# A change to a kernel

A Trainium2 kernel in raw Bass. Each change is traced through the code before it is run; then its result is given, and at the end why.

## The inputs

The reference program's inputs, by name, type and shape:

~~~text
x: float32 [16, 64, 256]
ctx_512: float32 [16, 64, 64]
L0_xattn_Wq: float32 [2048, 256]
L0_xattn_w_kc_q: float32 [16, 128, 192]
L0_xattn_w_kc_kv: float32 [16, 128, 64]
L0_xattn_W_qr: float32 [16, 192, 64]
L0_xattn_W_kr: float32 [16, 64, 64]
L0_xattn_Wo: float32 [256, 2048]
L0_ffn_router_w: float32 [16, 256]
L0_ffn_expert_bias: float32 [16]
L0_ffn_gate_proj: float32 [16, 256, 224]
L0_ffn_up_proj: float32 [16, 256, 224]
L0_ffn_down_proj: float32 [16, 224, 256]
~~~

## The kernel

This version passes the check below. Parts that the changes do not touch are left out, as marked.

~~~python
import math
from contextlib import ExitStack
import numpy as np
import concourse.bass as bass
from concourse import mybir
F32 = mybir.dt.float32
F16 = mybir.dt.float16
I32 = mybir.dt.int32
U32 = mybir.dt.uint32
ALU = mybir.AluOpType
ACT = mybir.ActivationFunctionType
AX = mybir.AxisListType
P = 128
B, S, D = 16, 64, 256
L, DC = 64, 64
H, K, CQ, R = 16, 128, 192, 64
E, F, TOPK = 16, 224, 4
T = B * S // P
IC = D // P
FH = F // 2
NP = H // 2
EPS = 1e-5
HALVES = (slice(0, 64), slice(64, 128))
XR = D + E + 1
CAP = B * S + P
ROWS = E * CAP
PH = 8
SEEN = 5
NT = (B * S * TOPK + PH * P - E) // P + E
UN = 8
BEHIND = 2
XB = 3
SURE = B * S * TOPK // P // UN
CH = 4
NG = -(-(NT + 1) // UN)
NOWHERE = 8192
C_IDN, C_ROPE_C, C_ROPE_S, C_HALF, C_IOTA, C_STEP, C_UPTO, C_G, C_GP, C_FLOOR, C_BASE, C_TRC, C_TRI, C_END = (
    int(v) for v in np.cumsum([0, P, DC, DC, 2, E, E * T, E * E, 1, 1, E, E, E, P]))
def build(nc, x, ctxd, const, wqrp, wkrb, kcqT_a, kcqp_b, wq, kckv, woT, rwT, bias, wgu, wd, out):
    with ExitStack() as es:
        def sb(name, shape, dt=F32):
            return es.enter_context(nc.sbuf_tensor(name, shape, dt))
        def sem(name):
            return es.enter_context(nc.semaphore(name))
        X = sb("X", [P, T, D])
        XNF = sb("XNF", [P, UN * XR])
        XN = XNF[:, 0:T * D].rearrange("p (t i) -> p t i", t=T)
        XNT = sb("XNT", [P, IC, T * P])
        KVD = sb("KVD", [P, B, DC])
        CN = sb("CN", [P, C_END])
        IDN = CN[:, C_IDN:C_IDN + P]
        RC = CN[:, C_ROPE_C:C_ROPE_C + DC]
        RS = CN[:, C_ROPE_S:C_ROPE_S + DC]
        HALF = CN[:, C_HALF:C_HALF + 2]
        IOTA = CN[:, C_IOTA:C_IOTA + E]
        STEP = CN[:, C_STEP:C_STEP + E * T].rearrange("p (e t) -> p e t", e=E)
        UPTO = CN[:, C_UPTO:C_UPTO + E * E].rearrange("p (e f) -> p e f", e=E)
        GCOL = CN[:, C_G:C_G + 1]
        GROW = CN[:, C_GP:C_GP + 1]
        FLOOR = CN[:, C_FLOOR:C_FLOOR + E]
        BASE = CN[:, C_BASE:C_BASE + E]
        TRC = CN[:, C_TRC:C_TRC + E]
        KR = sb("KR", [P, B, DC])
        KVT = sb("KVT", [P, B, L])
        QREG = sb("QREG", [P, H * CQ])
        WQR = QREG[:, NP * CQ:].rearrange("p (q c) -> p q c", q=NP)
        WKR = sb("WKR", [P, NP, P])
        WORK = sb("WORK", [P, 2 * H * K])
        KCA = WORK[:, 0:H * K].rearrange("p (h k) -> p h k", h=H)
        KCB = WORK[:, H * K:H * K + NP * K].rearrange("p (q k) -> p q k", q=NP)
        KT1 = WORK[:, H * K + NP * K:].rearrange("p (b d) -> p b d", d=DC)
        STAGE = sb("STAGE", [P, 2 * H * D])
        WQ = STAGE[:, 0:H * D].rearrange("p (h i) -> p h i", h=H)
        WO = STAGE[:, H * D:].rearrange("p (h i) -> p h i", h=H)
        WD = STAGE[0:FH, :].rearrange("p (e c i) -> p e c i", e=E, c=2)
        KCKV = sb("KCKV", [P, H, DC])
        CA = sb("CA", [P, H, DC])
        CB = sb("CB", [P, NP, 2, DC])
        EK = sb("EK", [P, H, DC])
        M = sb("M", [P, IC, H, DC])
        N = sb("N", [P, NP, D])
        GQ = QREG[:, 0:NP * P].rearrange("p (q n) -> p q n", q=NP)
        PR = WORK[:, 0:1024].rearrange("p (b q l) -> p b q l", b=2, q=NP)
        PT = WORK[:, 1024:2048].rearrange("p (b n) -> p b n", b=2)
        CT = WORK[:, 2048:3072].rearrange("p (q n) -> p q n", q=NP)
        NM = sb("NM", [P, 2, NP])
        SM = sb("SM", [P, 2, NP])
        RI = sb("RI", [P, 2, NP])
        ST6 = sb("ST6", [P, T, 6])
        MV = sb("MV", [P, T, 2])
        VE = sb("VE", [P, T])
        RSTD = sb("RSTD", [P, T])
# ... lines 93 to 96 left out
        MH = sb("MH", [P, 1])
        XE = sb("XE", [P, XB, XR])
        PADR = sb("PADR", [P, XR])
        XN2C = sb("XN2C", [P, IC, P])
        RW = sb("RW", [P, IC, E])
        BI = sb("BI", [P, E])
        LG = sb("LG", [P, E])
# ... lines 104 to 109 left out
        NAT = sb("NAT", [P, TOPK])
        S4 = sb("S4", [P, 1])
        R4 = sb("R4", [P, 1])
        OH = sb("OH", [P, TOPK, E])
        OW = sb("OW", [P, TOPK, E])
        OR = sb("OR", [P, TOPK, E])
        MT = sb("MT", [P, E], F16)
        TRI = sb("TRI", [P, P], F16)
        ONES = sb("ONES", [P, P], F16)
        RUN = sb("RUN", [P, E])
        RK = sb("RK", [P, E])
        PLACE = sb("PLACE", [P, XB, TOPK], I32)
        CMP = sb("CMP", [P, E, T])
        TE = sb("TE", [P, E])
        TR = sb("TR", [P, E])
        CUM = sb("CUM", [P, E, E])
        CS = sb("CS", [P, E])
        CI = sb("CI", [P, E])
        FL = sb("FL", [P, 3, E])
        EG = sb("EG", [P, 3])
        QE = sb("QE", [P, E])
        DQ = sb("DQ", [P, E])
        EXPG = sb("EXPG", [P, 1])
        NEXT = sb("NEXT", [P, 1])
        FROM = sb("FROM", [P, 1])
        BACK = sb("BACK", [P, P])
        MASK = sb("MASK", [P, P])
        DUMMY = sb("DUMMY", [P, 1])
        TAB = sb("TAB", [1, P], I32)
        TABR = sb("TABR", [1, P], I32)
        IDX = sb("IDX", [P, UN], U32)
        XG = XNF[:, :].rearrange("p (u i) -> p u i", u=UN)
        XGT = XNT[:, 0, 0:2 * IC * P].rearrange("p (t c n) -> p t c n", t=2, c=IC)
        YW = WORK[:, 0:UN * D].rearrange("p (u i) -> p u i", u=UN)
        WC = sb("WC", [P, UN])
        ZERO = sb("ZERO", [P, D])
        SUMA = M[:, :, :, :].rearrange("p c h d -> p (c h d)").rearrange("p (c i) -> p c i", c=CH)
        SUMB = N[:, :, :].rearrange("p q i -> p (q i)").rearrange("p (c i) -> p c i", c=CH)
        WGU = sb("WGU", [P, E, IC, 2 * F])
        SG = WORK[:, 3072:3072 + 2 * F].rearrange("p (b f) -> p b f", b=2)
        AC = WORK[:, 3584:3584 + 2 * F].rearrange("p (b f) -> p b f", b=2)
        ACT_T = CA[0:FH, :, :].rearrange("p h d -> p (h d)")[:, 0:4 * P].rearrange("p (b c n) -> p b c n", b=2, c=2)
        bank = [es.enter_context(nc.psum_tensor(f"bank{i}", [P, 512], F32)) for i in range(8)]
        ld = {n: sem(f"ld_{n}") for n in ("x0", "x1", "kv", "const", "qr0", "qr1", "kc0", "kc1", "wq0", "wq1", "wq2", "wq3",
                                          "kckv", "wo0", "wo1", "router", "wgu", "wd")}
        setup = sem("setup")
        ln_stats, ln_aggr, ln_eps, ln_rstd, ln_done = (sem(n) for n in ("ln_stats", "ln_aggr", "ln_eps", "ln_rstd", "ln_done"))
        ropa, ropc = sem("rope_products"), sem("rope_done")
        xt_done, xt_evac = sem("xt_done"), sem("xt_evac")
        kvt_done, kvt_evac = sem("kvt_done"), sem("kvt_evac")
        cb_zero, c_done, c_evac = sem("cb_zero"), sem("c_done"), sem("c_evac")
        ek_done, ek_evac = sem("ek_done"), sem("ek_evac")
        m_done, m_evac = sem("m_done"), sem("m_evac")
        n_done, n_evac = sem("n_done"), sem("n_evac")
# ... lines 164 to 167 left out
        ctx_done, ctx_evac = sem("ctx_done"), sem("ctx_evac")
# ... lines 169 to 178 left out
        casts, mt_done, rk_done, rk = sem("casts"), sem("mt_done"), sem("rk_done"), sem("rank_step")
# ... lines 180 to 187 left out
        rows = nc.dram_tensor("rows", (ROWS + P, XR), F32, kind="Internal").ap()
        odd = nc.dram_tensor("odd", (B * S, D), F32, kind="Internal").ap()
# ... lines 190 to 193 left out
        def no_tile(t):
            return isinstance(t, int) and not 0 <= t < T
# ... lines 196 to 202 left out
        def experts(engine, g, n, least=0, most=E - 1):
# ... lines 204 to 209 left out
        def positive(n):
            return not isinstance(n, int) or n > 0
# ... lines 212 to 215 left out
        def _(sp):
            def part(dst, src, g, n):
                h = slice(n * g, n * g + n)
                return sp.dma_start(dst[:, h, :], src[:, h, :])
            for g in range(2):
                part(WQR, wqrp, g, 4).then_inc(ld[f"qr{g}"], 16)
            for g in range(2):
                part(KCA, kcqT_a, g, 8).then_inc(ld[f"kc{g}"], 16)
                part(KCB, kcqp_b, g, 4).then_inc(ld[f"kc{g}"], 16)
            for g in range(4):
                part(WQ, wq, g, 4).then_inc(ld[f"wq{g}"], 16)
            sp.dma_start(KCKV[:, :, :], kckv).then_inc(ld["kckv"], 16)
            for g in range(2):
                part(WO, woT, g, 8).then_inc(ld[f"wo{g}"], 16)
            sp.dma_start(RW[:, :, :], rwT).then_inc(ld["router"], 16)
            sp.dma_start(BI[:, :], bias).then_inc(ld["router"], 16)
            sp.wait_ge(setup, 5)
            sp.dma_start(rows[0:ROWS, :].rearrange("(e c) i -> c e i", c=CAP)[0:P, :, :],
                         PADR[:, :].unsqueeze(1).to_broadcast([P, E, XR])).then_inc(padded, 16)
            sp.dma_start(rows[ROWS:ROWS + P, :], PADR[:, :]).then_inc(padded, 16)
            sp.dma_start(WGU[:, :, :, :], wgu).then_inc(ld["wgu"], 16)
            sp.wait_ge(m_done, 4)
            sp.wait_ge(n_done, 4)
            sp.dma_start(WD, wd).then_inc(ld["wd"], 16)
            sp.wait_ge(setup, 2)
            sp.dma_start(odd.rearrange("(t p) i -> p t i", p=P), ZERO[:, :].unsqueeze(1).to_broadcast([P, T, D])).then_inc(zeroed, 16)
            def store(t):
                sp.wait_ge(x1_done, t + 1)
# ... lines 244 to 289 left out
        def _(gp):
            gp.memset(ZERO[:, :], 0.0).then_inc(setup, 1)
            gp.memset(MH[:, :], -0.5).then_inc(setup, 1)
            gp.memset(CB[:, :, :, :], 0.0).then_inc(cb_zero, 1)
            gp.memset(NAT[:, :], math.e).then_inc(setup, 1)
            gp.memset(PADR[:, 0:D + E], 0.0).then_inc(setup, 1)
            gp.memset(PADR[:, D + E:XR], float(NOWHERE)).then_inc(setup, 1)
            gp.wait_ge(setup, 2)
            for u in range(2):
                gp.wait_ge(ln_eps, u + 1)
                h = slice(T // 2 * u, T // 2 * (u + 1))
                gp.tensor_tensor(RSTD[:, h], VE[:, h], MH[:, :].to_broadcast([P, T // 2]), ALU.pow).then_inc(ln_rstd, 1)
            gp.wait_ge(ld["kv"], 16)
            gp.wait_ge(ld["const"], 16)
            hd = DC // 2
            for lo in (0, hd):
                src = hd - lo
                gp.tensor_tensor(KT1[:, :, lo:lo + hd], KVD[:, :, src:src + hd],
                                 RS[:, lo:lo + hd].unsqueeze(1).to_broadcast([P, B, hd]), ALU.mult).then_inc(ropa, 1)
            gp.wait_ge(ropc, 1)
            def rstd2(t):
                if no_tile(t):
                    return
                gp.wait_ge(l2_eps, t + 1)
                gp.tensor_tensor(RSTD2[:, :], VE2[:, :], MH[:, :], ALU.pow).then_inc(l2_rstd, 1)
            def top(t):
                if no_tile(t):
# ... lines 317 to 319 left out
                if positive(t):
                    gp.wait_ge(xtra, 4 * t)
                gp.tensor_tensor(X4[:, :], NAT[:, :], D4[:, :], ALU.pow).then_inc(top_exp, 1)
            def place(t, ks=range(TOPK)):
                if no_tile(t):
# ... lines 325 to 372 left out
        def _(act):
            def evac(dst, src):
                return act.activation(dst, src, ACT.Copy)
            def part(dst, src, g, n):
                h = slice(n * g, n * g + n)
                return act.dma_start(dst[:, h, :], src[:, h, :])
            for g in range(2):
                part(WKR, wkrb, g, 4).then_inc(ld[f"qr{g}"], 16)
            for g in range(2):
                part(X, x, g, 4).then_inc(ld[f"x{g}"], 16)
            act.dma_start(CN[:, :], const).then_inc(ld["const"], 16)
            act.dma_start(KVD[:, :, :], ctxd).then_inc(ld["kv"], 16)
            def rotated(g):
                act.wait_ge(c_done, g + 1)
                evac(CA[:, 4 * g:4 * g + 4, :], bank[g][:, 0:256].rearrange("p (h d) -> p h d", h=4)).then_inc(c_evac, 1)
                act.wait_ge(cb_zero, 1)
                for u, lo in enumerate(HALVES):
                    evac(CB[lo, 2 * g:2 * g + 2, u, :],
                         bank[g][lo, 2 * P:2 * P + 2 * DC].rearrange("p (q d) -> p q d", q=2)).then_inc(c_evac, 1)
            def compressed(g):
                act.wait_ge(ek_done, g + 1)
                evac(EK[:, 4 * g:4 * g + 4, :],
                     bank[4 + g][:, 0:256].rearrange("p (h d) -> p h d", h=4)).then_inc(ek_evac, 1)
            def absorbed(g):
                act.wait_ge(m_done, g + 1)
                evac(M[:, :, 4 * g:4 * g + 4, :],
                     bank[g][:, :].rearrange("p (c h d) -> p c h d", c=IC, h=4)).then_inc(m_evac, 1)
            def inputs(g):
                act.wait_ge(xt_done, g + 1)
                evac(XNT[:, :, 2 * g * P:(2 * g + 2) * P],
                     bank[4 + g][:, :].rearrange("p (c n) -> p c n", c=IC)).then_inc(xt_evac, 1)
            for g in range(4):
                rotated(g)
            for g in range(4):
                compressed(g)
            for g in range(4):
                absorbed(g)
                inputs(g)
            act.wait_ge(setup, 2)
            def queries(t, g):
                if no_tile(t):
                    return
                act.wait_ge(g_done, 2 * t + g + 1)
                if positive(t):
                    act.wait_ge(s_done, 2 * t)
                evac(GQ[:, 4 * g:4 * g + 4, :], bank[g][:, :].rearrange("p (q n) -> p q n", q=4)).then_inc(g_evac, 1)
            def exp(t, b):
                if no_tile(t):
                    return
                act.wait_ge(max_done, 2 * t + b + 1)
                if positive(t):
                    act.wait_ge(pt_done, 2 * t + b - 1)
                for q in range(NP):
                    to = q if b == 0 else q ^ 1
                    act.activation(PR[:, b, to, :], bank[2 + b][:, q * L:(q + 1) * L], ACT.Exp, bias=NM[:, b, q:q + 1],
                                   accum_out=SM[:, b, to:to + 1]).then_inc(exp_done, 1)
            def pt(t, b):
                if no_tile(t):
                    return
                act.wait_ge(pt_done, 2 * t + b + 1)
                if positive(t):
                    act.wait_ge(ctx_done, 2 * t)
                evac(PT[:, b, :], bank[2 + b][:, :]).then_inc(pt_evac, 1)
            def latent(t, b):
                if no_tile(t):
                    return
                act.wait_ge(ctx_done, 2 * t + 2)
                if positive(t):
                    act.wait_ge(out_done, t)
                to = CT[:, :, 64 * b:64 * b + 64].rearrange("p (j r) s -> p j r s", r=2)
                if b:
                    to = to[:, :, ::-1, :]
                evac(to, bank[4 + b][:, :].rearrange("p (j r s) -> p j r s", j=NP // 2, r=2)).then_inc(ctx_evac, 1)
            def xt2(t):
                if no_tile(t):
                    return
                act.wait_ge(xt2_done, t + 1)
                if positive(t):
                    act.wait_ge(lg_done, t)
                evac(XN2C[:, :, :], bank[7][:, 0:D].rearrange("p (c n) -> p c n", c=IC)).then_inc(xt2_evac, 1)
            def step(i):
                xt2(i - 2)
                exp(i, 0)
                exp(i, 1)
                pt(i, 0)
                if i == T - 1:
                    act.wait_ge(setup, 5)
                    act.activation(DUMMY[:, :], PADR[:, 0:1], ACT.Silu).then_inc(warm, 1)
                queries(i + 1, 0)
                pt(i, 1)
                queries(i + 1, 1)
                if i < T - 1:
                    latent(i, 0)
                    latent(i, 1)
            queries(0, 0)
            queries(0, 1)
            for i in range(T):
                step(i)
            def index(q, j):
# ... lines 472 to 546 left out
        def _(dve):
            def output_weights(j):
                dve.wait_ge(n_done, j + 1)
                dve.tensor_copy(N[:, 2 * j:2 * j + 2, :],
                                bank[(6, 7, 4, 5)[j]][:, :].rearrange("p (h o) -> p h o", h=2)).then_inc(n_evac, 1)
            for u in range(2):
                half = range(T // 2 * u, T // 2 * (u + 1))
                dve.wait_ge(ld[f"x{u}"], 16)
                for t in half:
                    dve.bn_stats(ST6[:, t, :], X[:, t, :]).then_inc(ln_stats, 1)
                for t in half:
                    dve.wait_ge(ln_stats, t + 1)
                    dve.bn_aggr(MV[:, t, :], ST6[:, t, :]).then_inc(ln_aggr, 1)
                dve.wait_ge(ln_aggr, T // 2 * (u + 1))
                dve.tensor_scalar(VE[:, half.start:half.stop], MV[:, half.start:half.stop, 1], EPS, None,
                                  ALU.add).then_inc(ln_eps, 1)
            def normalize(u):
                dve.wait_ge(ln_rstd, u + 1)
                for t in range(T // 2 * u, T // 2 * (u + 1)):
                    dve.tensor_scalar(XN[:, t, :], X[:, t, :], MV[:, t, 0:1], RSTD[:, t:t + 1],
                                      ALU.subtract, ALU.mult).then_inc(ln_done, 1)
            normalize(0)
            dve.wait_ge(ld["kv"], 16)
            dve.wait_ge(ld["const"], 16)
            dve.tensor_tensor(KR[:, :, :], KVD[:, :, :], RC[:, :].unsqueeze(1).to_broadcast([P, B, DC]),
                              ALU.mult).then_inc(ropa, 1)
            dve.wait_ge(ropa, 3)
            dve.tensor_tensor(KR[:, :, :], KR[:, :, :], KT1[:, :, :], ALU.add).then_inc(ropc, 1)
            normalize(1)
            dve.wait_ge(kvt_done, 1)
            for v in range(2):
                dve.tensor_copy(KVT[:, :, :].rearrange("p (c v) l -> p v c l", v=2)[:, v, :, :],
                                bank[4 + v][:, :].rearrange("p (c l) -> p c l", c=B // 2)).then_inc(kvt_evac, 1)
            dve.wait_ge(setup, 2)
            def maximum(t, b):
                if no_tile(t):
                    return
                dve.wait_ge(s_done, 2 * t + b + 1)
                dve.tensor_reduce(NM[:, b, :], bank[2 + b][:, :].rearrange("p (q l) -> p q l", q=NP), AX.X, ALU.max,
                                  negate=True).then_inc(max_done, 1)
            def norm(t, b):
                if no_tile(t):
                    return
                u = 2 * t + b
                dve.wait_ge(exp_done, NP * (u + 1))
                dve.reciprocal(RI[:, b, :], SM[:, b, :]).then_inc(rcp_done, 1)
                dve.wait_ge(rcp_done, u + 1)
                dve.tensor_tensor(PR[:, b, :, :], PR[:, b, :, :], RI[:, b, :].unsqueeze(2).to_broadcast([P, NP, L]),
                                  ALU.mult).then_inc(norm_done, 1)
# ... lines 596 to 598 left out
            def residual(t):
                if no_tile(t):
                    return
                dve.wait_ge(out_done, t + 1)
                xt = X[:, bass.ds(t, 1), :].rearrange("p a i -> p (a i)")
                dve.tensor_tensor(xt, bank[6][:, 0:D], xt, ALU.add).then_inc(x1_done, 1)
                wait_alone(x1_done, t + 1)
                dve.bn_stats(ST62[:, :], xt).then_inc(l2_stats, 1)
                wait_alone(l2_stats, t + 1)
                dve.bn_aggr(MV2[:, :], ST62[:, :]).then_inc(l2_aggr, 1)
                dve.wait_ge(l2_aggr, t + 1)
                dve.tensor_scalar(VE2[:, :], MV2[:, 1:2], EPS, None, ALU.add).then_inc(l2_eps, 1)
            def norm2(t):
                if no_tile(t):
                    return
                dve.wait_ge(l2_rstd, t + 1)
                k = t % XB
                if t >= XB:
                    dve.wait_ge(xt2_done, t - XB + 1)
                    dve.wait_ge(sent[k], 16 * TOPK * (t // XB))
                    dve.tensor_scalar(XE[:, k, D + E:XR], XE[:, k, D + E:XR], float(XB * P), None, ALU.add).then_inc(tok_done, 1)
                dve.tensor_scalar(XE[:, k, 0:D], X[:, t, :], MV2[:, 0:1], RSTD2[:, :], ALU.subtract, ALU.mult).then_inc(l2_done, 1)
# ... lines 621 to 659 left out
            def weights(t):
                if no_tile(t):
                    return
                weights_scale(t)
                weights_place(t)
                weights_sum(t)
            def tally(t):
                if no_tile(t):
                    return
                if positive(t):
                    dve.wait_ge(rk, 2 * t)
                if t >= SEEN:
                    dve.wait_ge(floored, 1)
                dve.wait_ge(rk_done, t + 1)
                dve.tensor_tensor(RK[:, :], bank[6][:, D + P:D + P + E], RUN[:, :], ALU.add).then_inc(rk, 1)
                dve.wait_ge(rk, 2 * t + 1)
                dve.tensor_tensor(RUN[:, :], bank[6][:, D + P + E:D + P + 2 * E], RUN[:, :], ALU.add).then_inc(rk_read, 1)
                dve.tensor_tensor(OR[:, :, :], OH[:, :, :], RK[:, :].unsqueeze(1).to_broadcast([P, TOPK, E]),
                                  ALU.mult).then_inc(rk, 1)
                dve.wait_ge(rk, 2 * t + 2)
                if t >= XB:
                    dve.wait_ge(sent[t % XB], 16 * TOPK * (t // XB))
                with nc.allow_low_precision(reason="a sum of one whole number and of zeros is exact"):
                    dve.tensor_reduce(PLACE[:, t % XB, :], OR[:, :, :], AX.X, ALU.add).then_inc(place_done, 1)
                if t == SEEN - 1:
                    dve.wait_ge(rk_read, t + 1)
                    dve.tensor_tensor(RUN[:, :], RUN[:, :], FLOOR, ALU.max).then_inc(floored, 1)
            def step(i, first=False):
                maximum(i, 0)
                maximum(i, 1)
                if first:
                    for j in range(4):
                        output_weights(j)
                router(i - 2)
                norm(i, 0)
                residual(i - 1)
                norm(i, 1)
                norm2(i - 1)
                weights(i - 2)
                tally(i - 2)
            dve.tensor_copy(TRI[:, :], CN[:, C_TRI:C_TRI + P]).then_inc(casts, 1)
            dve.memset(ONES[:, :], 1.0).then_inc(casts, 1)
            dve.tensor_copy(RUN[:, :], STEP[:, :, 0]).then_inc(casts, 1)
            dve.memset(DQ[:, E - 1:E], float(2 * ROWS)).then_inc(casts, 1)
            for k in range(XB):
                dve.tensor_scalar(XE[:, k, D + E:XR], GCOL, float(k * P), None, ALU.add).then_inc(casts, 1)
            dve.wait_ge(casts, 4 + XB)
            for i in range(T):
                step(i, first=(i == 0))
            def weight(q, j, e):
                g = UN * q + j
                if outside(g):
                    return
                dve.wait_ge(gathered[j % UN], nth_gather(q, j))
                if positive(g - UN + 1):
                    dve.wait_ge(scaled, g - UN + 1)
                dve.tensor_copy(WC[:, j % UN:j % UN + 1], XG[:, j % UN, bass.ds(D + e, 1)]).then_inc(wc_done, 1)
# ... lines 717 to 774 left out
            def tables():
                dve.wait_ge(tab_done, 1)
                dve.tensor_copy(TABR[:, :], bank[7][0:1, P:2 * P]).then_inc(tab_ready, 1)
                dve.tensor_copy(TAB[:, PH:P - 1], bank[7][0:1, PH:P - 1]).then_inc(tab_ready, 1)
                dve.wait_ge(tab_ready, 4)
                dve.wait_ge(tab_done, 2)
                dve.tensor_scalar(MASK[:, :], bank[6][:, 0:P], GCOL, float(NOWHERE), ALU.is_gt, ALU.mult).then_inc(mask_ready, 1)
# ... lines 782 to 824 left out
            for c in range(CH):
                for a in range(2):
                    dve.wait_ge(part_in[a][c], 16)
                dve.tensor_tensor(SUMA[:, c, :], SUMA[:, c, :], SUMB[:, c, :], ALU.add).then_inc(summed, 1)
        @block.tensor
        def _(pe):
            def rotated(g):
                pe.wait_ge(ld[f"qr{g // 2}"], 32)
                for q in range(2 * g, 2 * g + 2):
                    o = (q % 2) * P
                    for u in HALVES:
                        pe.matmul(bank[g][u, o:o + P], WQR[:, q, u], WKR[:, q, :], start=True, stop=True)
                    o = 2 * P + (q % 2) * DC
                    for u in HALVES:
                        last = pe.matmul(bank[g][u, o:o + DC], WQR[:, q, P:CQ], WKR[:, q, u], start=True, stop=True)
                last.then_inc(c_done, 1)
            def compressed(g):
                pe.wait_ge(ld[f"kc{g // 2}"], 32)
                pe.wait_ge(c_evac, 3 * g + 3)
                for q in range(2 * g, 2 * g + 2):
                    o = (q % 2) * P
                    for v in range(2):
                        to = slice(o + v * DC, o + (v + 1) * DC)
                        for u in HALVES:
                            pe.matmul(bank[4 + g][u, to], KCB[:, q, u], CB[:, q, v, :], start=True, stop=False)
                        for u in HALVES:
                            last = pe.matmul(bank[4 + g][u, to], KCA[:, 2 * q + v, u], CA[:, 2 * q + v, :],
                                             start=False, stop=True)
                last.then_inc(ek_done, 1)
            def absorbed(g):
                pe.wait_ge(ld[f"wq{g}"], 16)
                pe.wait_ge(ek_evac, g + 1)
                for h in range(4 * g, 4 * g + 4):
                    for c in range(IC):
                        o = (4 * c + h % 4) * DC
                        for u in HALVES:
                            last = pe.matmul(bank[g][u, o:o + DC], WQ[:, h, c * P + u.start:c * P + u.stop], EK[:, h, :],
                                             start=True, stop=True)
                last.then_inc(m_done, 1)
            def inputs(g):
                pe.wait_ge(ld["const"], 16)
                pe.wait_ge(ek_evac, g + 1)
                pe.wait_ge(ln_done, 2 * g + 2)
                for t in (2 * g, 2 * g + 1):
                    for c in range(IC):
                        o = c * 2 * P + (t % 2) * P
                        last = pe.transpose(bank[4 + g][:, o:o + P], XN[:, t, c * P:(c + 1) * P], IDN)
                last.then_inc(xt_done, 1)
            def contexts():
                pe.wait_ge(ropc, 1)
                pe.wait_ge(xt_evac, 2)
                for b in range(B):
                    rows = HALVES[b % 2]
                    for u in HALVES:
                        last = pe.matmul(bank[4 + b % 2][u, (b // 2) * L:(b // 2 + 1) * L], KR[rows, b, :], IDN[rows, rows],
                                         start=True, stop=True)
                last.then_inc(kvt_done, 1)
            def output_weights(j):
                pe.wait_ge(ld["kckv"], 16)
                pe.wait_ge(ld[f"wo{j // 2}"], 16)
                pe.wait_ge(xt_evac, 4)
                pe.wait_ge(kvt_evac, 2)
                for h2 in range(2):
                    for p2 in range(2):
                        h = 4 * j + 2 * p2 + h2
                        last = pe.matmul(bank[(6, 7, 4, 5)[j]][64 * p2:64 * p2 + 64, h2 * D:(h2 + 1) * D], KCKV[:, h, :],
                                         WO[:, h, :], start=True, stop=True)
                last.then_inc(n_done, 1)
            pe.wait_ge(setup, 1)
            for _ in range(7):
                pe.matmul(bank[7][:, 0:D], ZERO[:, 0:P], ZERO[:, :], start=True, stop=True)
            for g in range(4):
                rotated(g)
            for g in range(4):
                compressed(g)
            for g in range(4):
                absorbed(g)
                inputs(g)
            contexts()
            def query(t, g, q):
                if no_tile(t):
                    return
                if q == 0 and positive(t):
                    pe.wait_ge(g_evac, 2 * t + g - 1)
                h = 8 * g + 2 * q
                for c in range(IC):
                    last = pe.matmul(bank[g][:, q * P:(q + 1) * P], M[:, c, h:h + 2, :].rearrange("p h d -> p (h d)"),
                                     XNT[:, c, bass.ts(t, P)], start=(c == 0), stop=(c == IC - 1))
                if q == 3:
                    last.then_inc(g_done, 1)
            def score(t, q):
                if no_tile(t):
                    return
                if q == 0 and positive(t):
                    pe.wait_ge(pt_evac, 2 * t)
                elif q == 0:
                    pe.wait_ge(kvt_evac, 2)
                if q in (0, 4):
                    pe.wait_ge(g_evac, 2 * t + 1 + q // 4)
                for b in range(2):
                    for lo in (0, 64):
                        to = lo if b == 0 else 64 - lo
                        m = pe.matmul(bank[2 + b][to:to + 64, q * L:(q + 1) * L], GQ[lo:lo + 64, q, 64 * b:64 * b + 64],
                                      KVT[lo:lo + 64, 2 * t + b, :], start=True, stop=True)
                if q == NP - 1:
                    m.then_inc(s_done, 2)
            def transposed(t, b):
                if no_tile(t):
                    return
                pe.wait_ge(norm_done, 2 * t + b + 1)
                for j in range(4):
                    last = pe.transpose(bank[2 + b][:, j * P:(j + 1) * P],
                                        PR[:, b, 2 * j:2 * j + 2, :].rearrange("p q l -> p (q l)"), IDN)
                last.then_inc(pt_done, 1)
            def attend(t):
                if no_tile(t):
                    return
                pe.wait_ge(pt_evac, 2 * t + 2)
                if positive(t):
                    pe.wait_ge(ctx_evac, 2 * t)
                for b in range(2):
                    for lo in (0, 64):
                        to = lo if b == 0 else 64 - lo
                        m = pe.matmul(bank[4 + b][to:to + 64, :],
                                      KR[lo:lo + 64, 2 * t + b, :],
                                      PT[lo:lo + 64, b, :], start=True, stop=True)
                m.then_inc(ctx_done, 2)
            def project(t, q):
                if no_tile(t):
                    return
                if q == 0:
                    pe.wait_ge(ctx_evac, 2 * t + 2)
                    if positive(t):
                        pe.wait_ge(x1_done, t)
                    if positive(t - 1):
                        pe.wait_ge(rk_read, t - 1)
                m = pe.matmul(bank[6][:, 0:D], CT[:, q, :], N[:, q, :], start=(q == 0), stop=(q == NP - 1))
                if q == NP - 1:
                    m.then_inc(out_done, 1)
            def route(t):
                if no_tile(t):
                    return
                pe.wait_ge(l2_done, t + 1)
                if positive(t):
                    pe.wait_ge(lg_read, t)
                for c in range(IC):
                    last = pe.transpose(bank[7][:, c * P:(c + 1) * P], XE[:, t % XB, c * P:(c + 1) * P], IDN)
                last.then_inc(xt2_done, 1)
            def logits(t):
                if no_tile(t):
                    return
                pe.wait_ge(xt2_evac, t + 1)
                if not positive(t):
                    pe.wait_ge(ld["router"], 32)
                for c in range(IC):
                    last = pe.matmul(bank[7][:, D:D + E], XN2C[:, c, :], RW[:, c, :], start=(c == 0), stop=(c == IC - 1))
                last.then_inc(lg_done, 1)
            def ranks(t):
                if no_tile(t):
                    return
                pe.wait_ge(mt_done, t + 1)
                if positive(t):
                    pe.wait_ge(rk_read, t)
                pe.matmul(bank[6][:, D + P:D + P + E], TRI[:, :], MT[:, :], start=True, stop=True)
                pe.matmul(bank[6][:, D + P + E:D + P + 2 * E], ONES[:, :], MT[:, :], start=True, stop=True).then_inc(rk_done, 1)
            def step(i, first=False):
                for q in range(NP):
                    score(i, q)
                route(i - 2)
                if first:
                    for j in range(4):
                        output_weights(j)
                for q in range(2):
                    project(i - 1, q)
                logits(i - 2)
                for q in range(2, NP):
                    project(i - 1, q)
                transposed(i, 0)
                for q in range(4):
                    query(i + 1, 0, q)
                transposed(i, 1)
                for q in range(4):
                    query(i + 1, 1, q)
                if not no_tile(i - 1):
                    pe.wait_ge(x1_done, i)
                ranks(i - 2)
                if first:
                    pe.wait_ge(n_evac, 4)
                attend(i)
            pe.wait_ge(setup, 2)
            for g in range(2):
                pe.wait_ge(m_evac, 2 * g + 2)
                pe.wait_ge(xt_evac, 1)
                for q in range(4):
                    query(0, g, q)
            for i in range(T):
                step(i, first=(i == 0))
            def tables():
                pe.wait_ge(lg_read, T)
                pe.wait_ge(rk_read, T)
                pe.wait_ge(tb, 15)
                pe.matmul(bank[7][0:1, 0:P], EXPG[:, :], IDN, start=True, stop=True)
                pe.matmul(bank[7][0:1, P:2 * P], FROM[:, :], IDN, start=True, stop=True).then_inc(tab_done, 1)
                pe.wait_ge(tb, 16)
                pe.matmul(bank[6][:, 0:P], BACK[:, :], IDN, start=True, stop=True).then_inc(tab_done, 1)
            pe.wait_ge(ld["wgu"], 16)
            pe.wait_ge(ld["wd"], 16)
            def turn(q, j):
# ... lines 1033 to 1132 left out
_OUT = ((B, S, D), "float32")
def kernel(**inputs):
# ... lines 1135 to 1137 left out
    def w(name):
        return a["L0_xattn_" + name]
# ... lines 1140 to 1151 left out
    const = np.concatenate([np.eye(P, dtype=np.float32), np.concatenate([cos, cos]), np.concatenate([sin, sin]),
                            np.repeat(np.eye(2, dtype=np.float32), P // 2, axis=0),
                            np.tile(np.arange(E, dtype=np.float32), (P, 1)),
                            np.tile((np.arange(E)[:, None] * CAP + np.arange(T) * P).astype(np.float32).reshape(1, E * T), (P, 1)),
                            np.tile(upto.reshape(1, E * E), (P, 1)),
                            np.arange(P, dtype=np.float32).reshape(P, 1), P * (np.arange(P, dtype=np.float32) - (PH - 1)).reshape(P, 1), np.tile(phase, (P, 1)), ahead], axis=1)
# ... lines 1158 to 1179 left out
    args = [nc.dram_tensor(k, v.shape, mybir.dt.from_np(v.dtype), kind="ExternalInput").ap() for k, v in arrays.items()]
    res = nc.dram_tensor("out", (B * S, D), F32, kind="ExternalOutput").ap()
# ... lines 1182 to 1185 left out
~~~

## The check

Each version is built for the chip and then run in the instruction-level simulator with its race detector on. The run must end, and the outputs must be finite and agree with the reference within bounds. A version can fail by a data race, a semaphore race, a deadlock, NaN or inf, wrong values, a read of memory that it has not written, or a refusal by the build. The simulator fills memory that was never written with NaN and refuses most reads of bytes that still belong to an earlier tile.

## Change 1, to the kernel above

~~~diff
--- before.py
+++ after.py
@@ -26,6 +26,7 @@
 ROWS = E * CAP
 PH = 8
 SEEN = 5
+FIRST = 2
 NT = (B * S * TOPK + PH * P - E) // P + E
 UN = 8
 BEHIND = 2
@@ -150,14 +151,14 @@
         AC = WORK[:, 3584:3584 + 2 * F].rearrange("p (b f) -> p b f", b=2)
         ACT_T = CA[0:FH, :, :].rearrange("p h d -> p (h d)")[:, 0:4 * P].rearrange("p (b c n) -> p b c n", b=2, c=2)
         bank = [es.enter_context(nc.psum_tensor(f"bank{i}", [P, 512], F32)) for i in range(8)]
-        ld = {n: sem(f"ld_{n}") for n in ("x0", "x1", "kv", "const", "qr0", "qr1", "kc0", "kc1", "wq0", "wq1", "wq2", "wq3",
+        ld = {n: sem(f"ld_{n}") for n in ("x0", "x1", "kv", "const0", "const1", "qr0", "qr1", "kc0", "kc1", "wq0", "wq1", "wq2", "wq3",
                                           "kckv", "wo0", "wo1", "router", "wgu", "wd")}
         setup = sem("setup")
         ln_stats, ln_aggr, ln_eps, ln_rstd, ln_done = (sem(n) for n in ("ln_stats", "ln_aggr", "ln_eps", "ln_rstd", "ln_done"))
         ropa, ropc = sem("rope_products"), sem("rope_done")
         xt_done, xt_evac = sem("xt_done"), sem("xt_evac")
         kvt_done, kvt_evac = sem("kvt_done"), sem("kvt_evac")
-        cb_zero, c_done, c_evac = sem("cb_zero"), sem("c_done"), sem("c_evac")
+        cb_zero, c_done, ca_evac, cb_evac = sem("cb_zero"), sem("c_done"), sem("ca_evac"), sem("cb_evac")
         ek_done, ek_evac = sem("ek_done"), sem("ek_evac")
         m_done, m_evac = sem("m_done"), sem("m_evac")
         n_done, n_evac = sem("n_done"), sem("n_evac")
@@ -220,13 +221,14 @@
             for g in range(2):
                 part(WQR, wqrp, g, 4).then_inc(ld[f"qr{g}"], 16)
             for g in range(2):
-                part(KCA, kcqT_a, g, 8).then_inc(ld[f"kc{g}"], 16)
                 part(KCB, kcqp_b, g, 4).then_inc(ld[f"kc{g}"], 16)
             for g in range(4):
                 part(WQ, wq, g, 4).then_inc(ld[f"wq{g}"], 16)
             sp.dma_start(KCKV[:, :, :], kckv).then_inc(ld["kckv"], 16)
             for g in range(2):
                 part(WO, woT, g, 8).then_inc(ld[f"wo{g}"], 16)
+            sp.dma_start(X[:, FIRST:T, :], x[:, FIRST:T, :]).then_inc(ld["x1"], 16)
+            sp.dma_start(CN[:, C_HALF:], const[:, C_HALF:]).then_inc(ld["const1"], 16)
             sp.dma_start(RW[:, :, :], rwT).then_inc(ld["router"], 16)
             sp.dma_start(BI[:, :], bias).then_inc(ld["router"], 16)
             sp.wait_ge(setup, 5)
@@ -295,18 +297,19 @@
             gp.memset(PADR[:, 0:D + E], 0.0).then_inc(setup, 1)
             gp.memset(PADR[:, D + E:XR], float(NOWHERE)).then_inc(setup, 1)
             gp.wait_ge(setup, 2)
-            for u in range(2):
+            def rstd(u, h):
                 gp.wait_ge(ln_eps, u + 1)
-                h = slice(T // 2 * u, T // 2 * (u + 1))
-                gp.tensor_tensor(RSTD[:, h], VE[:, h], MH[:, :].to_broadcast([P, T // 2]), ALU.pow).then_inc(ln_rstd, 1)
+                gp.tensor_tensor(RSTD[:, h], VE[:, h], MH[:, :].to_broadcast([P, h.stop - h.start]), ALU.pow).then_inc(ln_rstd, 1)
+            rstd(0, slice(0, FIRST))
             gp.wait_ge(ld["kv"], 16)
-            gp.wait_ge(ld["const"], 16)
+            gp.wait_ge(ld["const0"], 16)
             hd = DC // 2
             for lo in (0, hd):
                 src = hd - lo
                 gp.tensor_tensor(KT1[:, :, lo:lo + hd], KVD[:, :, src:src + hd],
                                  RS[:, lo:lo + hd].unsqueeze(1).to_broadcast([P, B, hd]), ALU.mult).then_inc(ropa, 1)
             gp.wait_ge(ropc, 1)
+            rstd(1, slice(FIRST, T))
             def rstd2(t):
                 if no_tile(t):
                     return
@@ -379,16 +382,13 @@
             for g in range(2):
                 part(WKR, wkrb, g, 4).then_inc(ld[f"qr{g}"], 16)
             for g in range(2):
-                part(X, x, g, 4).then_inc(ld[f"x{g}"], 16)
-            act.dma_start(CN[:, :], const).then_inc(ld["const"], 16)
+                part(KCA, kcqT_a, g, 8).then_inc(ld[f"kc{g}"], 16)
+            act.dma_start(X[:, 0:FIRST, :], x[:, 0:FIRST, :]).then_inc(ld["x0"], 16)
+            act.dma_start(CN[:, 0:C_HALF], const[:, 0:C_HALF]).then_inc(ld["const0"], 16)
             act.dma_start(KVD[:, :, :], ctxd).then_inc(ld["kv"], 16)
             def rotated(g):
                 act.wait_ge(c_done, g + 1)
-                evac(CA[:, 4 * g:4 * g + 4, :], bank[g][:, 0:256].rearrange("p (h d) -> p h d", h=4)).then_inc(c_evac, 1)
-                act.wait_ge(cb_zero, 1)
-                for u, lo in enumerate(HALVES):
-                    evac(CB[lo, 2 * g:2 * g + 2, u, :],
-                         bank[g][lo, 2 * P:2 * P + 2 * DC].rearrange("p (q d) -> p q d", q=2)).then_inc(c_evac, 1)
+                evac(CA[:, 4 * g:4 * g + 4, :], bank[g][:, 0:256].rearrange("p (h d) -> p h d", h=4)).then_inc(ca_evac, 1)
             def compressed(g):
                 act.wait_ge(ek_done, g + 1)
                 evac(EK[:, 4 * g:4 * g + 4, :],
@@ -400,14 +400,15 @@
             def inputs(g):
                 act.wait_ge(xt_done, g + 1)
                 evac(XNT[:, :, 2 * g * P:(2 * g + 2) * P],
-                     bank[4 + g][:, :].rearrange("p (c n) -> p c n", c=IC)).then_inc(xt_evac, 1)
+                     bank[4 + g % 2][:, :].rearrange("p (c n) -> p c n", c=IC)).then_inc(xt_evac, 1)
             for g in range(4):
                 rotated(g)
             for g in range(4):
                 compressed(g)
-            for g in range(4):
-                absorbed(g)
-                inputs(g)
+            absorbed(0)
+            absorbed(1)
+            inputs(0)
+            absorbed(2)
             act.wait_ge(setup, 2)
             def queries(t, g):
                 if no_tile(t):
@@ -452,6 +453,9 @@
                 evac(XN2C[:, :, :], bank[7][:, 0:D].rearrange("p (c n) -> p c n", c=IC)).then_inc(xt2_evac, 1)
             def step(i):
                 xt2(i - 2)
+                if i == 1:
+                    inputs(2)
+                    inputs(3)
                 exp(i, 0)
                 exp(i, 1)
                 pt(i, 0)
@@ -461,10 +465,13 @@
                 queries(i + 1, 0)
                 pt(i, 1)
                 queries(i + 1, 1)
+                if i == 0:
+                    inputs(1)
                 if i < T - 1:
                     latent(i, 0)
                     latent(i, 1)
             queries(0, 0)
+            absorbed(3)
             queries(0, 1)
             for i in range(T):
                 step(i)
@@ -548,35 +555,42 @@
             def output_weights(j):
                 dve.wait_ge(n_done, j + 1)
                 dve.tensor_copy(N[:, 2 * j:2 * j + 2, :],
-                                bank[(6, 7, 4, 5)[j]][:, :].rearrange("p (h o) -> p h o", h=2)).then_inc(n_evac, 1)
-            for u in range(2):
-                half = range(T // 2 * u, T // 2 * (u + 1))
+                                bank[6 + j % 2][:, :].rearrange("p (h o) -> p h o", h=2)).then_inc(n_evac, 1)
+            def statistics(u, some):
                 dve.wait_ge(ld[f"x{u}"], 16)
-                for t in half:
+                for t in some:
                     dve.bn_stats(ST6[:, t, :], X[:, t, :]).then_inc(ln_stats, 1)
-                for t in half:
+                for t in some:
                     dve.wait_ge(ln_stats, t + 1)
                     dve.bn_aggr(MV[:, t, :], ST6[:, t, :]).then_inc(ln_aggr, 1)
-                dve.wait_ge(ln_aggr, T // 2 * (u + 1))
-                dve.tensor_scalar(VE[:, half.start:half.stop], MV[:, half.start:half.stop, 1], EPS, None,
+                dve.wait_ge(ln_aggr, some.stop)
+                dve.tensor_scalar(VE[:, some.start:some.stop], MV[:, some.start:some.stop, 1], EPS, None,
                                   ALU.add).then_inc(ln_eps, 1)
-            def normalize(u):
+            def normalize(u, some):
                 dve.wait_ge(ln_rstd, u + 1)
-                for t in range(T // 2 * u, T // 2 * (u + 1)):
+                for t in some:
                     dve.tensor_scalar(XN[:, t, :], X[:, t, :], MV[:, t, 0:1], RSTD[:, t:t + 1],
                                       ALU.subtract, ALU.mult).then_inc(ln_done, 1)
-            normalize(0)
+            dve.wait_ge(cb_zero, 1)
+            for g in range(4):
+                dve.wait_ge(c_done, g + 1)
+                for u, lo in enumerate(HALVES):
+                    dve.tensor_copy(CB[lo, 2 * g:2 * g + 2, u, :],
+                                    bank[4 + g][lo, 2 * P:2 * P + 2 * DC].rearrange("p (q d) -> p q d", q=2)).then_inc(cb_evac, 1)
+            statistics(0, range(0, FIRST))
+            normalize(0, range(0, FIRST))
             dve.wait_ge(ld["kv"], 16)
-            dve.wait_ge(ld["const"], 16)
+            dve.wait_ge(ld["const0"], 16)
             dve.tensor_tensor(KR[:, :, :], KVD[:, :, :], RC[:, :].unsqueeze(1).to_broadcast([P, B, DC]),
                               ALU.mult).then_inc(ropa, 1)
             dve.wait_ge(ropa, 3)
             dve.tensor_tensor(KR[:, :, :], KR[:, :, :], KT1[:, :, :], ALU.add).then_inc(ropc, 1)
-            normalize(1)
             dve.wait_ge(kvt_done, 1)
             for v in range(2):
                 dve.tensor_copy(KVT[:, :, :].rearrange("p (c v) l -> p v c l", v=2)[:, v, :, :],
-                                bank[4 + v][:, :].rearrange("p (c l) -> p c l", c=B // 2)).then_inc(kvt_evac, 1)
+                                bank[6 + v][:, :].rearrange("p (c l) -> p c l", c=B // 2)).then_inc(kvt_evac, 1)
+            output_weights(0)
+            output_weights(1)
             dve.wait_ge(setup, 2)
             def maximum(t, b):
                 if no_tile(t):
@@ -688,22 +702,30 @@
                 maximum(i, 0)
                 maximum(i, 1)
                 if first:
-                    for j in range(4):
-                        output_weights(j)
+                    output_weights(2)
+                    output_weights(3)
+                    statistics(1, range(FIRST, T))
                 router(i - 2)
                 norm(i, 0)
+                if first:
+                    normalize(1, range(FIRST, T // 2))
                 residual(i - 1)
                 norm(i, 1)
+                if first:
+                    normalize(1, range(T // 2, T))
+                    routing_constants()
                 norm2(i - 1)
                 weights(i - 2)
                 tally(i - 2)
-            dve.tensor_copy(TRI[:, :], CN[:, C_TRI:C_TRI + P]).then_inc(casts, 1)
-            dve.memset(ONES[:, :], 1.0).then_inc(casts, 1)
-            dve.tensor_copy(RUN[:, :], STEP[:, :, 0]).then_inc(casts, 1)
-            dve.memset(DQ[:, E - 1:E], float(2 * ROWS)).then_inc(casts, 1)
-            for k in range(XB):
-                dve.tensor_scalar(XE[:, k, D + E:XR], GCOL, float(k * P), None, ALU.add).then_inc(casts, 1)
-            dve.wait_ge(casts, 4 + XB)
+            def routing_constants():
+                dve.wait_ge(ld["const1"], 16)
+                dve.tensor_copy(TRI[:, :], CN[:, C_TRI:C_TRI + P]).then_inc(casts, 1)
+                dve.memset(ONES[:, :], 1.0).then_inc(casts, 1)
+                dve.tensor_copy(RUN[:, :], STEP[:, :, 0]).then_inc(casts, 1)
+                dve.memset(DQ[:, E - 1:E], float(2 * ROWS)).then_inc(casts, 1)
+                for k in range(XB):
+                    dve.tensor_scalar(XE[:, k, D + E:XR], GCOL, float(k * P), None, ALU.add).then_inc(casts, 1)
+                dve.wait_ge(casts, 4 + XB)
             for i in range(T):
                 step(i, first=(i == 0))
             def weight(q, j, e):
@@ -836,11 +858,12 @@
                         pe.matmul(bank[g][u, o:o + P], WQR[:, q, u], WKR[:, q, :], start=True, stop=True)
                     o = 2 * P + (q % 2) * DC
                     for u in HALVES:
-                        last = pe.matmul(bank[g][u, o:o + DC], WQR[:, q, P:CQ], WKR[:, q, u], start=True, stop=True)
+                        last = pe.matmul(bank[4 + g][u, o:o + DC], WQR[:, q, P:CQ], WKR[:, q, u], start=True, stop=True)
                 last.then_inc(c_done, 1)
             def compressed(g):
                 pe.wait_ge(ld[f"kc{g // 2}"], 32)
-                pe.wait_ge(c_evac, 3 * g + 3)
+                pe.wait_ge(ca_evac, g + 1)
+                pe.wait_ge(cb_evac, 2 * g + 2)
                 for q in range(2 * g, 2 * g + 2):
                     o = (q % 2) * P
                     for v in range(2):
@@ -862,50 +885,54 @@
                                              start=True, stop=True)
                 last.then_inc(m_done, 1)
             def inputs(g):
-                pe.wait_ge(ld["const"], 16)
-                pe.wait_ge(ek_evac, g + 1)
+                pe.wait_ge(ld["const0"], 16)
                 pe.wait_ge(ln_done, 2 * g + 2)
+                if g < 2:
+                    pe.wait_ge(ek_evac, g + 1)
+                else:
+                    pe.wait_ge(xt_evac, g - 1)
                 for t in (2 * g, 2 * g + 1):
                     for c in range(IC):
                         o = c * 2 * P + (t % 2) * P
-                        last = pe.transpose(bank[4 + g][:, o:o + P], XN[:, t, c * P:(c + 1) * P], IDN)
+                        last = pe.transpose(bank[4 + g % 2][:, o:o + P], XN[:, t, c * P:(c + 1) * P], IDN)
                 last.then_inc(xt_done, 1)
             def contexts():
                 pe.wait_ge(ropc, 1)
-                pe.wait_ge(xt_evac, 2)
+                pe.wait_ge(ek_evac, 4)
                 for b in range(B):
                     rows = HALVES[b % 2]
                     for u in HALVES:
-                        last = pe.matmul(bank[4 + b % 2][u, (b // 2) * L:(b // 2 + 1) * L], KR[rows, b, :], IDN[rows, rows],
+                        last = pe.matmul(bank[6 + b % 2][u, (b // 2) * L:(b // 2 + 1) * L], KR[rows, b, :], IDN[rows, rows],
                                          start=True, stop=True)
                 last.then_inc(kvt_done, 1)
             def output_weights(j):
                 pe.wait_ge(ld["kckv"], 16)
                 pe.wait_ge(ld[f"wo{j // 2}"], 16)
-                pe.wait_ge(xt_evac, 4)
-                pe.wait_ge(kvt_evac, 2)
+                if j < 2:
+                    pe.wait_ge(kvt_evac, j + 1)
+                else:
+                    pe.wait_ge(n_evac, j - 1)
                 for h2 in range(2):
                     for p2 in range(2):
                         h = 4 * j + 2 * p2 + h2
-                        last = pe.matmul(bank[(6, 7, 4, 5)[j]][64 * p2:64 * p2 + 64, h2 * D:(h2 + 1) * D], KCKV[:, h, :],
+                        last = pe.matmul(bank[6 + j % 2][64 * p2:64 * p2 + 64, h2 * D:(h2 + 1) * D], KCKV[:, h, :],
                                          WO[:, h, :], start=True, stop=True)
                 last.then_inc(n_done, 1)
             pe.wait_ge(setup, 1)
-            for _ in range(7):
+            for _ in range(6):
                 pe.matmul(bank[7][:, 0:D], ZERO[:, 0:P], ZERO[:, :], start=True, stop=True)
             for g in range(4):
                 rotated(g)
             for g in range(4):
                 compressed(g)
-            for g in range(4):
-                absorbed(g)
-                inputs(g)
-            contexts()
             def query(t, g, q):
                 if no_tile(t):
                     return
                 if q == 0 and positive(t):
                     pe.wait_ge(g_evac, 2 * t + g - 1)
+                if q == 0:
+                    pe.wait_ge(m_evac, 2 * g + 2)
+                    pe.wait_ge(xt_evac, t // 2 + 1)
                 h = 8 * g + 2 * q
                 for c in range(IC):
                     last = pe.matmul(bank[g][:, q * P:(q + 1) * P], M[:, c, h:h + 2, :].rearrange("p h d -> p (h d)"),
@@ -954,6 +981,7 @@
                     return
                 if q == 0:
                     pe.wait_ge(ctx_evac, 2 * t + 2)
+                    pe.wait_ge(n_evac, 4)
                     if positive(t):
                         pe.wait_ge(x1_done, t)
                     if positive(t - 1):
@@ -992,8 +1020,10 @@
                     score(i, q)
                 route(i - 2)
                 if first:
-                    for j in range(4):
-                        output_weights(j)
+                    output_weights(3)
+                if i == 1:
+                    inputs(2)
+                    inputs(3)
                 for q in range(2):
                     project(i - 1, q)
                 logits(i - 2)
@@ -1005,18 +1035,28 @@
                 transposed(i, 1)
                 for q in range(4):
                     query(i + 1, 1, q)
+                if first:
+                    inputs(1)
                 if not no_tile(i - 1):
                     pe.wait_ge(x1_done, i)
                 ranks(i - 2)
                 if first:
-                    pe.wait_ge(n_evac, 4)
+                    pe.wait_ge(xt_evac, 2)
                 attend(i)
             pe.wait_ge(setup, 2)
-            for g in range(2):
-                pe.wait_ge(m_evac, 2 * g + 2)
-                pe.wait_ge(xt_evac, 1)
-                for q in range(4):
-                    query(0, g, q)
+            absorbed(0)
+            absorbed(1)
+            inputs(0)
+            absorbed(2)
+            for q in range(4):
+                query(0, 0, q)
+            absorbed(3)
+            contexts()
+            output_weights(0)
+            output_weights(1)
+            for q in range(4):
+                query(0, 1, q)
+            output_weights(2)
             for i in range(T):
                 step(i, first=(i == 0))
             def tables():
~~~

### Trace

1. The hunks, in diff order.
- `FIRST = 2` is added.
- `const` is split into `const0` and `const1`; `c_evac` is split into `ca_evac` and `cb_evac`.
- SP: the `KCA` loads go away; a load of `X[:, 2:8]` and one of `CN[:, C_HALF:]` are added.
- GpSimd: `rstd(0)` covers tiles 0-1; `rstd(1)` covers tiles 2-7 and comes after `ropc`.
- ACT queue: the `KCA` loads, `X[:, 0:2]`, and `CN` up to `C_HALF`.
- ACT: `rotated` evacuates only `CA`. `inputs(g)` reads bank 4 + g % 2. `inputs(1)` sits in step 0 and `inputs(2)`, `inputs(3)` in step 1; `absorbed(3)` follows `queries(0, 0)`.
- DVE: evacuates `CB` from banks 4-7, `KVT` from banks 6-7, and `N` from banks 6-7. Statistics, normalization and `routing_constants` are spread over step 0.
- PE: the `CB` products go to bank 4+g; `inputs`, `contexts`, `output_weights` and `query` get new waits, banks and places; the warm-up has 6 matmuls.
- PE steps: `project` waits `n_evac`; `attend(0)` waits `xt_evac` 2.

2. Loads. `kc0` and `kc1` still receive 16 from KCA and 16 from KCB, and PE waits for 32, the full sum. The queue of each half does not matter. `x0`, `x1`, `const0` and `const1` have one DMA and a wait of 16 each. IDN, RC and RS lie below C_HALF, so `const0` covers the transposes and the rope. GCOL, STEP and the TRI columns are read by `routing_constants` after `ld["const1"]` 16. Uses in the left-out routing lines are not judged. The DVE calls of `router` for real tiles begin at step 2, after that wait.

3. `rotated` and `compressed`. For g=3, PE writes bank 3 columns 0-255 and bank 7 columns 256-383. The warm-up also writes bank 7, on PE itself, and nothing reads it. ACT reads bank g while DVE reads bank 4+g, so the two readers are in different banks. `compressed(3)` waits `ca_evac` 4 and `cb_evac` 8, and DVE gives two increments per g. The `CB` copies follow `cb_zero` 1. Both sides of each DVE copy are on partitions `lo`, with fp32 PSUM input and SBUF output: legal.

4. Could the DVE order deadlock? DVE waits c_done 1..4 (PE, needing only qr loads and ZERO), then x0, then ln_rstd 1. GpSimd gives the latter after ln_eps 1. Then ropa 3 comes from one DVE and two GpSimd products, and GpSimd goes past `ropc` to `rstd(1)`. kvt_done 1 needs PE `contexts`, which stands after `query(0, 0)` and `absorbed(3)`. Those need xt_evac 1, m_evac 2 and ek_evac 4, all from ACT work placed earlier. ACT's `queries(0, 0)` needs g_done 1, issued before PE's `absorbed(3)`. The chain has no cycle.

5. Banks of the prologue. `query(0, 0)` writes bank 0 after m_evac 2, which follows the bank-0 evacuation. `query(0, 1)` writes bank 1 after m_evac 4. `score(0)` writes banks 2 and 3 after those same waits. `contexts` writes banks 6 and 7 after ek_evac 4, so ACT has read EK groups 2 and 3. `output_weights(0)` and `(1)` wait kvt_evac 1 and 2; `(2)` waits n_evac 1 for bank 6 and `(3)` n_evac 2 for bank 7. `project(0)` waits n_evac 4 before bank 6.

6. Query tiles. `t // 2 + 1` gives xt_evac 1 for tiles 0-1, 2 for tiles 2-3, 3 for tiles 4-5 and 4 for tiles 6-7, matching two tiles per `inputs`. `query(2)` is in step 1, after `inputs(1)` of step 0; `query(4)` is in step 3, after `inputs(2)`.

7. Step 0. PE: scores, `output_weights(3)`, `transposed(0, 0)`, `query(1, 0)`, `transposed(0, 1)`, `query(1, 1)`, `inputs(1)`, `attend(0)`. ACT: exps, `pt(0, 0)`, `queries(1, 0)`, `pt(0, 1)`, `queries(1, 1)`, `inputs(1)`, `latent(0, 0)`, `latent(0, 1)`. DVE: maxima, N groups 2 and 3, `statistics(1)`, `norm(0, 0)`, tiles 2-3 (ln_done 4), `norm(0, 1)`, tiles 4-7 (ln_done 8). `inputs(1)` waits ln_done 4 and ek_evac 2. `attend(0)` waits pt_evac 2 and xt_evac 2, so banks 4 and 5 are both evacuated before it overwrites them. No cycle appears.

8. Step 1: what protects the contexts in banks 4 and 5? `attend(0)` writes both and gives ctx_done 2. ACT reads bank 4 in `latent(0, 0)` and bank 5 in `latent(0, 1)`, raising ctx_evac to 2. PE's next work in order is `score(1, q)`, an empty `route(-1)`, `inputs(2)`, `inputs(3)`, then `project(0, 0)`.
`inputs(2)` transposes into `bank[4 + g % 2]`, bank 4, and `inputs(3)` into bank 5. Is there a wait on ctx_evac before them?
- `score(1, 0)` waits pt_evac 2 and g_evac 3; `score(1, 4)` waits g_evac 4. ACT gives g_evac 4 in `queries(1, 1)`, before both latents.
- `inputs(2)` waits const0, ln_done 6 and `pe.wait_ge(xt_evac, g - 1)`, which is 1; `inputs(3)` waits ln_done 8 and xt_evac 2. The second xt_evac comes from ACT `inputs(1)`, again before the latents.
- The ctx_evac 2 wait is in `project(0, 0)`, behind both.

9. Could ln_done carry the order indirectly? DVE reaches ln_done 8 through exp_done 16, ln_rstd 2, n_done 4 and x1. GpSimd gives ln_rstd 2 after ropc and ln_eps 2. None of these depends on `latent(0)`. DVE's first step-1 wait is s_done, which PE gives, and `residual(0)` comes later still. ACT runs its queue in order, but PE observes only increments that precede the latents. Nothing orders the bank-4 transposes after `latent(0, 0)`, nor the bank-5 ones after `latent(0, 1)`.

10. Same bytes? `latent` reads `bank[4 + b][:, :]`, all partitions and all 512 columns. `inputs(2)` writes columns 0-511 on all 128 partitions. This is a write over a read of identical bytes by two engines, and also a possible bank collision: the Trainium skill's PSUM page states that two engines in one bank and quadrant are not arbitrated, so software must order them. The 32 score matmuls lying between give distance in time, not an order.

11. Remaining places. `attend(1)` waits pt_evac 4, which ACT gives after `inputs(2)` and `inputs(3)` of step 1, and also ctx_evac 2, so it is ordered. `WD` over STAGE waits m_done 4 and n_done 4, covering WQ and WO; the X and const loads precede it on SP, so no deadlock follows. GQ and WQR are disjoint (columns 0-1023 against 1536 onward). CT overlays KCB, whose last readers precede ek_done.

12. Weighing. Loads, bank moves of the prologue, counts and queue orders close. One fault stands: in step 1 PE reuses banks 4 and 5 for `inputs(2)` and `inputs(3)` with no wait for the latent evacuations of tile 0. The race detector is expected to report this unordered write against the ACT reads. Values might come out right on the likely timing, but the missing order holds on every schedule. The forecast is a data race.

Verdict before the run: it fails with a data race (chance of passing: 7 in 100).

### Result

The version failed with a data race.

~~~text
PsumBankConflict: PSUM bank conflict (core 0): PE WRITE(bank4) and the earlier Activation READ(bank4) both use PSUM bank 4, partitions 0-31, and nothing orders them: the earlier instruction is Activation instruction #44 and engine PE is only synchronized with Activation instructions through #43.
Prior Instruction I-1157 : ACT Activation wait:S[ctx_done]>=2 out=[dt.float32@WORK_set+2048:[[4096, 128], [128, 8], [1, 64]]] in=[dt.float32@bank4_set:[[512, 128], [1, 512]], 0, 1, 0] func=ActivationFunctionType.Copy  update:S[ctx_evac]++1
Current Instruction I-4028 :  PE Matmult wait:S[xt_evac]>=1 out=[dt.float32@bank4_set:[[512, 128], [1, 128]]] in=[dt.float32@CN_set:[[836, 128], [1, 128]], dt.float32@XNF_set+1024:[[2184, 128], [1, 128]]] start_tensor_calc=True stop_tensor_calc=True is_transpose=True tile_size=(128, 128) tile_position=(0, 0) 
~~~

## Trying a fix

Steps 8 and 9 found this: Activation #44, waiting `ctx_done` 2, is `latent(0, 0)` reading bank 4; the PE transpose of `XNF_set+1024` is tile 4 in `inputs(2)`. Bank 5 in `inputs(3)` has the same slip. Each needs its `ctx_evac` count, 1 and 2.

~~~diff
--- before.py
+++ after.py
@@ -892,4 +892,5 @@
                 else:
                     pe.wait_ge(xt_evac, g - 1)
+                    pe.wait_ge(ctx_evac, g - 1)
                 for t in (2 * g, 2 * g + 1):
                     for c in range(IC):
~~~

`inputs(2)` now waits `ctx_evac` 1 and `inputs(3)` waits 2, so each transpose group follows the latent read of its bank. Both increments come from ACT step 0, which needs only `attend(0)`, already issued by PE, so no cycle arises. The second increment follows the first in ACT order, so the wait for 1 is safe. The remaining risk is a second fault in left-out lines, such as an early use of a `const1` column. Chance of passing: 86 in 100.

The patched version passed the check.

The pass shows that the check asks for no order on `inputs(2)` and `inputs(3)` beyond the one after the latent reads; the patched version was not run on a chip. The patch cures the fault. The bank 5 wait was not tested alone. It takes away only the overlap of these transposes with the latent reads of their own banks, which is the fault, and moves no part of the change back. The printed code shows no further place to mend.

## Why change 1 failed

The deciding rule is that of the Trainium skill's PSUM page: software must order two engines on one bank and quadrant. Before the change, all `inputs` transposes ran in the prologue, and `output_weights` awaited `xt_evac` 4 before any `attend`. The change puts `inputs(2)` and `inputs(3)`, which used banks 6 and 7, behind `attend(0)` and into banks 4 and 5.

On a chip an overlap raises `PSUM_COLLISION`, and an early transpose overwrites unread contexts. How often the timing gives this is not run.

The trace in hindsight. Step 8 decided it: the waits before `inputs(2)` were listed with their values, and `ctx_evac` 2 was found only behind them. Step 9 ruled out an indirect order through `ln_done`, and step 10 fixed the shared bytes; these hold.

The failing run settles the bank 4 pair. The bank 5 pair was read from the code and not reported by a run; the patched version orders both. Step 2 left the constants used in unprinted routing lines unjudged, and the pass of the patched version gives no sign of a fault there.

To carry over. When a prologue product moves into the steady loop, list every access by another engine to the PSUM bank and quadrants that it writes there. Check that the two are ordered: where the access comes first, the writing engine must have waited, directly or through a chain of waits, on that access's own increment or on one ordered after it. An earlier increment from the same engine does not cover it.
